# A change to a kernel

A Trainium2 kernel in raw Bass. Each change is traced through the code before it is run; then its result is given, and at the end why.

## The inputs

The reference program's inputs, by name, type and shape:

~~~text
L0_attn_x: float32 [2, 512, 512]
L0_attn_wq: float32 [512, 4096]
L0_attn_wk: float32 [512, 1024]
L0_attn_wv: float32 [512, 1024]
L0_attn_wo: float32 [4096, 512]
L0_ffn_gate_w: int32 [512, 1792]
L0_ffn_gate_z: int32 [4, 1792]
L0_ffn_gate_s: float32 [4, 1792]
L0_ffn_up_w: int32 [512, 1792]
L0_ffn_up_z: int32 [4, 1792]
L0_ffn_up_s: float32 [4, 1792]
L0_ffn_down_w: int32 [1792, 512]
L0_ffn_down_z: int32 [14, 512]
L0_ffn_down_s: float32 [14, 512]
~~~

## The kernel

This version passes the check below. Parts that the changes do not touch are left out, as marked.

~~~python
from contextlib import ExitStack
import numpy as np
import concourse.bass as bass
from concourse import mybir
F32 = mybir.dt.float32
F32R = mybir.dt.float32r
I32 = mybir.dt.int32
ALU = mybir.AluOpType
ACT = mybir.ActivationFunctionType
P = 128
BATCH, SEQ, HID = 2, 512, 512
TOK = BATCH * SEQ
KT = HID // P
# ... lines 14 to 19 stand in the diff
EPS = 1e-5
MASKED = -3.0e38
def wait(eng, sem, count):
    if isinstance(count, int) and count <= 0:
        return
    eng.wait_ge(sem, count)
def three_passes(pe, out, stat, mov, first, last, grown=False):
    pe.matmul(out, stat[1], mov[0], start=first, stop=False, skip_group_check=grown)
    pe.matmul(out, stat[0], mov[1], start=False, stop=False, skip_group_check=grown)
    return pe.matmul(out, stat[0], mov[0], start=False, stop=last, skip_group_check=grown)
class Shared:
# ... lines 31 to 33 left out
    def __init__(self, nc, ctx):
        sb = lambda name, shape, dt=F32: ctx.enter_context(nc.sbuf_tensor(name, shape, dt))
        sem = lambda name: ctx.enter_context(nc.semaphore(name))
        self.ident = sb("ident_sb", [P, P])
# ... lines 38 to 44 left out
        self.kept = sb("kept", [P, 2, GQ * P])
# ... lines 46 to 50 left out
        self.sums_in = sem("sums_in")
        self.pt_split = sem("pt_split")
        self.ps = ctx.enter_context(nc.psum_tensor("ps", [P, 8, 512], F32))
# ... lines 54 to 61 left out
        self.y_ready = sem("y_ready")
# ... lines 63 to 75 left out
    def silu(self, act, n, e):
        act.wait_ge(self.gu_ready, n * 8 + (2 * e + 1))
        wait(act, self.mid_done, n * 4 + (e - 1))
        act.activation(self.tables[:, e % 2, :], self.ps[:, 2 * (e % 2) + GATE, :], ACT.Silu).then_inc(self.silu_done, 1)
    def middle(self, dve, n, e):
        dve.wait_ge(self.gu_ready, n * 8 + (2 * e + 2))
        dve.wait_ge(self.silu_done, n * 4 + (e + 1))
        dve.tensor_tensor(self.kept[:, e % 2, :], self.tables[:, e % 2, :], self.ps[:, 2 * (e % 2) + UP, :],
                          ALU.mult).then_inc(self.mid_done, 1)
# ... lines 85 to 92 left out
class FfnWeights:
    def __init__(self, sh, weights):
        self.sh, self.weights = sh, weights
# ... lines 96 to 107 left out
    def load(self, eng, n, at, kind, ii, pair):
        sh, s = self.sh, self.ring_slot(at)
        wait(eng, sh.scaled, self.index(n, at) - sh.RING + 1)
        self.fetch(eng, s, kind, 2 * pair + ii)
    def fetch(self, eng, s, kind, blk):
        sh = self.sh
# ... lines 114 to 127 left out
    def dequantise(self, dve, n, at):
        sh, s, q = self.sh, self.ring_slot(at), at % Shared.DQ
# ... lines 130 to 132 left out
        wait(dve, sh.w_split, k - sh.DQ + 1)
        dve.tensor_tensor(sh.dq(q), w, z, ALU.subtract).then_inc(sh.zero_off, 1)
        dve.wait_ge(sh.zero_off, k + 1)
        dve.tensor_tensor(sh.dq(q), sh.dq(q), sc, ALU.mult).then_inc(sh.scaled, 1)
    def load_next(self, eng, k, kind, blk):
        sh, s = self.sh, k % Shared.RING
        wait(eng, sh.scaled, k - sh.RING + 1)
# ... lines 140 to 146 left out
    def hi(self, act, n, at, kind, ii):
        act.wait_ge(self.sh.scaled, self.index(n, at) + 1)
        act.activation(self.target(kind, ii)[0], self.sh.dq(at % Shared.DQ), ACT.Copy).then_inc(self.sh.w_hi_done, 1)
    def lo(self, pool, n, at, kind, ii):
        hi, lo = self.target(kind, ii)
        pool.wait_ge(self.sh.w_hi_done, self.index(n, at) + 1)
        pool.tensor_tensor(lo, self.sh.dq(at % Shared.DQ), hi.bitcast(F32), ALU.subtract).then_inc(self.sh.w_split, 1)
SEVEN_FROM = 1
# ... lines 155 to 158 left out
class Sums:
    STEPS = 10
    def __init__(self, nc, sh, sb):
        self.sh = sh
        self.t = sb("sum_t", [P, 4, 2, P])
        self.more = sb("sum_more", [P, 2, 2, P])
        self.hi = sb("sum_hi_part", [P, 4, 2, P], F32R)
# ... lines 166 to 169 left out
        sh = self.sh
        x = sh.xt_hi if part == 0 else sh.xt_lo
        return x[:, 2 * row:2 * row + 2, bass.ds(self.column(g) + hf * 512, P)].bitcast(F32)
    def row(self, i):
# ... lines 174 to 178 left out
        to, a, b, op, needs = (
            (t1, x(0, 0, 1), x(0, 0, 0), ALU.subtract, None),
            (first, x(1, 0, 1), x(1, 0, 0), ALU.subtract, None),
            (t1, t1, first, ALU.add, 2),
            (t3, x(0, 1, 1), x(0, 0, 1), ALU.subtract, None),
            (second, x(1, 1, 1), x(1, 0, 1), ALU.subtract, None),
# ... lines 185 to 194 left out
    def high(self, act, g, i):
        act.wait_ge(self.sh.sum_step, g * self.STEPS + ((6, 10)[i] - self.STEPS))
        act.activation(self.half(self.hi, i), self.half(self.t, i), ACT.Copy).then_inc(self.sh.sum_hi, 1)
    def low(self, pool, g, i):
# ... lines 199 to 201 left out
        pool.tensor_tensor(self.half(self.t, i).bitcast(F32R), self.half(self.t, i), self.half(self.hi, i).bitcast(F32),
                           ALU.subtract).then_inc(self.sh.sum_lo, 1)
    def store(self, eng, g):
        sh = self.sh
# ... lines 206 to 217 left out
class Seven:
# ... lines 219 to 221 left out
    def __init__(self, nc, sh, fw, sb, sem):
        self.sh, self.fw = sh, fw
        flat = lambda t: t[:, :, :, :].rearrange("p a k c -> p (a k) c").bitcast(F32)
        self.t_hi = sb("t_hi", [P, 4, 2, 512], F32R)
        pair_of = lambda which: [sb(f"seven_{which}_{part}", [P, 7, 2, P], F32R) for part in ("hi", "lo")]
# ... lines 227 to 234 left out
        self.t_lo = [sb("t_lo_first", [P, 2, 2, 512], F32R)]
# ... lines 236 to 240 left out
        sh.sums_in_sbuf = [flat(self.t_hi), flat(self.t_lo[0]), flat(self.t_lo[1])]
# ... lines 242 to 256 left out
    def row(self, kind):
# ... lines 258 to 260 left out
    def dequantise(self, dve, blk, kind):
        sh, k = self.sh, self.index_of(blk, kind)
# ... lines 263 to 270 left out
        row = self.row(kind)
        dve.tensor_tensor(row, w, z, ALU.subtract).then_inc(sh.zero_off, 1)
        dve.wait_ge(sh.zero_off, k + 1)
        dve.tensor_tensor(row, row, sc, ALU.mult).then_inc(sh.scaled, 1)
    def part(self, w, blk, first, last):
        return w[blk % 2][:, first:last + 1, :, :].rearrange("p m k c -> p (m k c)")
    def hi_up(self, act, blk):
# ... lines 278 to 280 left out
        act.activation(self.part(self.w_hi, blk, U1, U2), self.row(UP), ACT.Copy).then_inc(self.sh.w_hi_done, 1)
    def hi_gate(self, act, blk):
        act.wait_ge(self.sh.scaled, self.index_of(blk, GATE) + 1)
        act.activation(self.part(self.w_hi, blk, G2, G2), self.row(GATE)[:, 256:512], ACT.Copy).then_inc(self.sh.w_hi_done, 1)
    def hi_s(self, act, blk, i):
        act.wait_ge(self.s_made, 4 * blk + 3 + i)
        act.activation(self.part(self.w_hi, blk, S1 + 2 * i, S2 + 2 * i),
                       self.s[:, 2 * i:2 * i + 2, :].rearrange("p m c -> p (m c)"), ACT.Copy).then_inc(self.s_hi_done, 1)
    def hi_down(self, act, blk):
        act.wait_ge(self.sh.scaled, self.index_of(blk, DOWN) + 1)
        n, ii = SEVEN_FROM + blk // 2, blk % 2
        act.activation(self.fw.down_target(n, ii)[0], self.row(DOWN), ACT.Copy).then_inc(self.sh.w_hi_done, 1)
    def split(self, pool, blk, first, last, value, done):
        pool.tensor_tensor(self.part(self.w_lo, blk, first, last), value,
                           self.part(self.w_hi, blk, first, last).bitcast(F32), ALU.subtract).then_inc(done, 1)
# ... lines 296 to 299 left out
        sh, up, gate, s = self.sh, self.row(UP), self.row(GATE), self.s
# ... lines 301 to 315 left out
    def lo_down(self, pool, blk):
        k = self.index_of(blk, DOWN)
        hi, lo = self.fw.down_target(SEVEN_FROM + blk // 2, blk % 2)
        pool.wait_ge(self.sh.w_hi_done, k + 1)
        pool.tensor_tensor(lo, self.row(DOWN), hi.bitcast(F32), ALU.subtract).then_inc(self.sh.w_split, 1)
    def product(self, pe, blk, which, bank, first, token_parts):
        for kt in range(2):
            hi, lo = token_parts(kt)
# ... lines 324 to 333 left out
        sh, a = self.sh, self.A[blk % 2]
# ... lines 335 to 367 left out
    def copy(self, act, blk, i):
        act.wait_ge(self.made, 7 * blk + (self.DONE_P1, self.DONE_P6, self.DONE_P7)[i])
        wait(act, self.added, 3 * blk - (2, 0, 1)[i])
        act.activation(self.copies[:, i, :], self.bank(self.A[blk % 2]), ACT.Copy).then_inc(self.copied, 1)
    def add_up1(self, dve, blk):
        dve.wait_ge(self.made, 7 * blk + self.DONE_P2)
        dve.wait_ge(self.copied, 3 * blk + 1)
        dve.tensor_tensor(self.bank(self.B), self.bank(self.B), self.copies[:, 0, :], ALU.add).then_inc(self.added, 1)
    def add_gate2(self, dve, blk):
        dve.wait_ge(self.copied, 3 * blk + 3)
        wait(dve, self.seven_silu, 2 * blk - 1)
        dve.tensor_tensor(self.gate2[:, :], self.bank(self.C), self.copies[:, 2, :], ALU.add).then_inc(self.added, 1)
    def add_up2(self, dve, blk):
        dve.wait_ge(self.made, 7 * blk + self.DONE_P3)
        dve.tensor_tensor(self.bank(self.C), self.bank(self.C), self.copies[:, 1, :], ALU.add).then_inc(self.added, 1)
    def silu_gate2(self, act, blk):
        act.wait_ge(self.added, 3 * blk + 2)
        wait(act, self.seven_mid, 2 * blk)
        act.activation(self.sh.tables[:, 1, :], self.gate2[:, :], ACT.Silu).then_inc(self.seven_silu, 1)
    def silu_gate1(self, act, blk):
        act.wait_ge(self.made, 7 * blk + self.DONE_P4)
        wait(act, self.seven_mid, 2 * blk - 1)
        act.activation(self.sh.tables[:, 0, :], self.bank(self.A[blk % 2]), ACT.Silu).then_inc(self.seven_silu, 1)
    def middle(self, dve, blk, hf, mid_split):
# ... lines 392 to 395 left out
        dve.tensor_tensor(self.sh.kept[:, hf, :], self.sh.tables[:, hf, :], self.bank(self.C if hf else self.B),
                          ALU.mult).then_inc(self.seven_mid, 1)
def ffn_block(nc, sh, fw, x, out, sem):
    gu_ready = sh.gu_ready
    with ExitStack() as ctx:
        sb = lambda name, shape, dt=F32: ctx.enter_context(nc.sbuf_tensor(name, shape, dt))
        mid = sh.kept
        sv = Seven(nc, sh, fw, sb, sem)
        res = sv.res
        mid_hi, mid_lo, acc = sv.mid_hi, sv.mid_lo, sv.acc
        ps = sh.ps
# ... lines 407 to 423 left out
        def moves(sp):
# ... lines 425 to 430 left out
            sp.wait_ge(sv.made, 7 * (BLOCKS - 1))
            sp.wait_ge(sh.w_split, sv.index_of(BLOCKS - 1, GATE) + 1)
            sp.dma_start(res[:, :, :], x.rearrange("(t p) h -> p t h", p=P)).then_inc(res_in, 16)
            for t in range(TT):
                if t == TT - 1:
                    break
                sp.wait_ge(joined, t + 1)
                sp.dma_start(out[t * P:(t + 1) * P, :], res[:, t, :]).then_inc(stored, 16)
            for i, half in enumerate(HALVES):
                sp.wait_ge(last_joined, i + 1)
                sp.dma_start(out[(TT - 1) * P:TT * P, half], res[:, TT - 1, half]).then_inc(stored, 16)
            sp.wait_ge(stored, 16 * (TT + 1))
        def products(pe):
            def gate_up(n, e):
                ii = ORDER[e][0]
                for kind in (GATE, UP):
                    wait(pe, sh.w_split, (fw.index(n, kind) if ii else fw.index(n, kind - 3)) + 1)
                    if kind == GATE:
                        wait(pe, silu_done, n * 4 + (e - 1))
                    else:
                        wait(pe, mid_done, n * 4 + (e - 1))
                    sh.gate_up(pe, e, kind)
            def down(after, t, last=False, cols=slice(0, HID), bank=None):
# ... lines 454 to 456 left out
                pe.wait_ge(sh.w_split, fw.index(after, -3 if last else -1) + 1)
                wait(pe, acc_done, after * TT + (bank - TT - 4 + 1))
# ... lines 459 to 474 left out
        def high_parts(act):
            def hi_of_mid(n, ii, hf):
# ... lines 477 to 481 left out
                wait(act, down_ready, before)
                act.activation(mid_hi[:, place(n, ii, hf), :], mid[:, hf, :], ACT.Copy).then_inc(mid_hi_done, 1)
# ... lines 484 to 521 left out
            for t in range(TT - 1):
                act.wait_ge(acc_done, TT * (PAIRS - 1) + t + 1)
                wait(act, gated, t - 3)
                act.activation(gate_of(t), acc[:, t, :], ACT.Silu).then_inc(gate_done, 1)
            for i, half in enumerate(HALVES):
                act.wait_ge(acc_done, TT * PAIRS + i)
                wait(act, gated, TT - 4 + i)
                act.activation(gate_of(TT - 1 + i)[:, half], acc[:, TT - 1, half], ACT.Silu).then_inc(gate_done, 1)
        def low_parts(pool):
            def split_mid(n, ii, hf):
                pool.wait_ge(mid_hi_done, n * 4 + (2 * ii + hf + 1))
                q = place(n, ii, hf)
                pool.tensor_tensor(mid_lo[:, q, :], mid[:, hf, :], mid_hi[:, q, :].bitcast(F32),
                                   ALU.subtract).then_inc(mid_split, 1)
# ... lines 536 to 552 left out
            for t in range(TT - 1):
# ... lines 554 to 556 left out
                pool.tensor_tensor(res[:, t, :], acc[:, t, :], res[:, t, :], ALU.add).then_inc(joined, 1)
        def sums(dve):
            def accumulate(after, t):
# ... lines 560 to 562 left out
                else:
                    dve.tensor_tensor(acc[:, t, :], ps_down[:, t % 4, :], acc[:, t, :], ALU.add).then_inc(acc_done, 1)
            def gate(t):
                dve.wait_ge(gate_done, t + 1)
                dve.tensor_tensor(acc[:, t, :], gate_of(t), sh.y[:, t, :], ALU.mult).then_inc(gated, 1)
            sv.dequantise(dve, 0, UP)
            dve.wait_ge(sh.pt_split, NKV * BATCH * (2 * QB - 1))
# ... lines 570 to 610 left out
            for i, half in enumerate(HALVES):
                dve.wait_ge(down_ready, PAIRS * TT + i)
                dve.tensor_tensor(acc[:, t, half], ps_down[:, (t + i) % 4, half], acc[:, t, half], ALU.add).then_inc(acc_done, 1)
# ... lines 614 to 616 left out
            for i, half in enumerate(HALVES):
                dve.wait_ge(gate_done, t + i + 1)
                dve.tensor_tensor(gate_of(t + i)[:, half], gate_of(t + i)[:, half], sh.y[:, t, half], ALU.mult).then_inc(last_gated, 1)
            for i, half in enumerate(HALVES):
# ... lines 621 to 627 stand in the diff
    UNITS = NKV * BATCH
    ident, xt_hi, xt_lo, y, w_hi, w_lo = sh.ident, sh.xt_hi, sh.xt_lo, sh.y, sh.w_hi, sh.w_lo
    raw = [sh.work[:, s, :] for s in range(RING)]
    roped = sh.work[:, Shared.ROPE_AT:Shared.ROPE_AT + 2, :]
    roped_first = [sh.work[:, Shared.ROPE_AT + row, :] for row in (0, 1, -4, -3)]
# ... lines 633 to 635 left out
    SUMMED = 3
    TURN = 6
    with ExitStack() as ctx:
# ... lines 639 to 661 stand in the diff
        total = sb("total", [P, GQ])
        waited = sb("waited", [P, 1])
        preload = sb("preload", [P, 2])
        inv = sb("inv", [P, GQ])
# ... lines 666 to 677 stand in the diff
        ident_ld = sem("ident_ld")
        stat_done = sem("stat_done")
        var_done = sem("var_done")
# ... lines 681 to 689 left out
        table_in = sem("table_in")
# ... lines 691 to 696 left out
        v_hi_done = sem("v_hi_done")
        sin_done = sem("sin_done")
        cos_done = sem("cos_done")
# ... lines 700 to 706 stand in the diff
        probs_ready = sem("probs_ready")
        pt_ready = sem("pt_ready")
        kept_done = sem("kept_done")
# ... lines 710 to 712 left out
        o_hi_done = sem("o_hi_done")
        idle_in = sem("idle_in")
        o_split = sem("o_split")
        y_ready = sh.y_ready
        y_added = sem("y_added")
# ... lines 718 to 722 left out
        def windows(j):
            return range(0 if j else 1, 2)
        def parts(unit, j):
            return unit * (2 * QB - 1) + (2 * j - 1 if j else 0)
        def in_loop(g):
            return not isinstance(g, int)
        def load_weight(eng, g, p):
            s = p % RING
            wait(eng, w_split, g * NPIECE + (p - RING + 1))
            if p >= WO_:
                src = wo[bass.ds(g * (GQ * P) + (p - WO_) * P, P), :]
                dst = raw[s][:, :]
            else:
                w, col = (wk, g * P) if p == K_ else (wv, g * P) if p == V_ else (wq, g * (GQ * P) + (p - Q_) * P)
# ... lines 737 to 742 stand in the diff
                return flat(w_hi), flat(w_lo)
            half = (g & 1) * (GQ * HID)
            at = bass.ds(half + (p - WO_) * HID, HID)
            return wo_hi[:, at], wo_lo[:, at]
        def weight_hi(act, g, p):
            act.wait_ge(raw_in[p % RING], g * 32 + (p // RING + 1) * 16)
            act.activation(split_target(g, p)[0], raw[p % RING][:, :], ACT.Copy).then_inc(w_hi_done, 1)
        def weight_lo(pool, g, p):
            pool.wait_ge(w_hi_done, g * NPIECE + (p + 1))
            hi, lo = split_target(g, p)
            pool.tensor_tensor(lo, raw[p % RING][:, :], hi.bitcast(F32), ALU.subtract).then_inc(w_split, 1)
# ... lines 754 to 760 left out
        def row_of(unit, b, i):
            return roped_first[i % 4] if isinstance(unit, int) and unit == 0 else roped[:, (5 * b + i) % 2, :]
# ... lines 763 to 768 left out
        def first_unit(g, b):
            return isinstance(g, int) and (g, b) == (0, 0)
# ... lines 771 to 774 left out
        def moves(sp):
            def load_x(tiles):
                for t in tiles:
                    sp.dma_start(xin[:, t, :], x[t * P:(t + 1) * P, :]).then_inc(x_in[t], 16)
            load_x(range(0, GROUP, 2))
            for p in range(2):
                load_weight(sp, 0, p)
# ... lines 782 to 788 stand in the diff
            def body(g, last):
                if not last:
                    for p in range(NPIECE):
                        load_weight(sp, g + 1, p)
                if in_loop(g):
                    made_sums.store(sp, g)
            over_heads(sp, body)
            sp.wait_ge(sh.sums_out, (NKV - 2) * 32)
            sp.wait_ge(w_split, NKV * NPIECE)
            for at in range(-2, 0):
                fw.load(sp, 0, at, *FIRST[at + 2], 0)
            for at, (kind, ii, pair) in enumerate(IN_BODY[:EARLY_LOADS]):
                if at == 1:
                    sp.wait_ge(y_ready, (NKV - 1) * TT)
                    for i in range(2):
                        Sums.load(sp, sh, 1 + i, 1, slice(4 * i, 4 * i + 4))
                if at == 3:
                    sp.wait_ge(scores_ready, UNITS * QB - QB)
                    Sums.load(sp, sh, 0, 0, slice(0, 8))
                fw.load(sp, 0, at, kind, ii, pair)
        def products(pe):
            def project(g, unit, b, k):
                wait(pe, w_split, g * NPIECE + (k + 1))
                wait(pe, proj_drained, unit * PROJ + (k - 2 if k >= 3 else FREE[b][k]))
                for t in range(KT):
                    cols = slice(b * SEQ, (b + 1) * SEQ)
                    last = three_passes(pe, bank(b, k), (w_hi[:, k, t, :], w_lo[:, k, t, :]),
                                        (xt_hi[:, t, cols], xt_lo[:, t, cols]), t == 0, t == KT - 1)
                last.then_inc(proj_ready, 1)
            def turn_v(unit, b):
                if isinstance(unit, int) and unit == 0:
                    pe.wait_ge(v_drained, 1)
                else:
                    pe.wait_ge(proj_drained, unit * PROJ + TURN)
# ... lines 823 to 838 stand in the diff
                    last = pe.transpose(ps_pt[:, h * P:(h + 1) * P], probs[:, h, :], ident[:, :])
                last.then_inc(pt_ready, 1)
            def weigh_values(n, unit, b, j):
                pe.wait_ge(proj_drained, unit * PROJ + PROJ)
                wait(pe, o_split, n)
                for i, w in enumerate(windows(j)):
                    pe.wait_ge(pt_split, parts(unit, j) + (i + 1))
                    v = [t[:, b, j - 1 + w, :] for t in (v_hi, v_lo)]
                    last = three_passes(pe, ps_o[:, :], v, (pt_hi[:, w, :], pt_lo[:, w, :]), i == 0, w == 1)
                last.then_inc(o_ready, 1)
            def project_out(g, b, j):
                if (b, j) == (0, 0):
                    if isinstance(g, int) and g == 0:
                        return
                    owner = g + 1
                else:
                    owner = g
                    wait(pe, w_split, g * NPIECE + NPIECE)
# ... lines 857 to 865 stand in the diff
                for t in range(group * GROUP, (group + 1) * GROUP):
                    pe.wait_ge(xn_done, t + 1)
                    for k in range(KT):
                        last = pe.transpose(ps[:, t, k * P:(k + 1) * P], xin[:, t, k * P:(k + 1) * P], ident[:, :])
                    last.then_inc(turned, 1)
            def ffn_product(e, kind, ks=range(KT)):
                if ks[0] == 0:
                    pe.wait_ge(sh.w_split, fw.index(0, kind if ORDER[e][0] else kind - 2) + 1)
                    if e == 0:
                        pe.wait_ge(proj_drained, UNITS * PROJ - (1 if kind == GATE else 0))
                    if (e, kind) == (1, UP):
                        pe.wait_ge(kept_done, UNITS * (2 * QB - 1))
# ... lines 878 to 908 left out
            def body(g, last):
                for b in range(2):
# ... lines 911 to 913 left out
                    for j in range(QB):
# ... lines 915 to 928 left out
                        elif not ahead:
                            ffn_product(1, GATE, range(2) if j < QB - 1 else range(2, KT))
                        project_out(g, b, j)
                        if last and b == 0 and j == QB - 1:
                            ffn_product(0, GATE)
                        if not ahead and j == QB - 1:
                            ffn_product(1, UP, range(2))
                        weigh_values(n, unit, b, j)
                        if not ahead and j == QB - 1:
                            ffn_product(1, UP, range(2, KT))
                        if ahead and j < QB - 1 and after(g, b, j):
                            project(gn, un, bn, after(g, b, j))
# ... lines 941 to 962 stand in the diff
                for h in range(GQ):
                    act.activation(probs[:, h, :], probs[:, h, :], ACT.Copy, scale=inv[:, h:h + 1]).then_inc(probs_ready, 1)
            def hi_of_probs(unit, j):
# ... lines 966 to 974 stand in the diff
                act.activation(root[:, cols], var[:, cols], ACT.Sqrt).then_inc(root_done, 1)
            def hi_of_x(group):
                for t in range(group * GROUP, (group + 1) * GROUP):
                    act.wait_ge(turned, t + 1)
                    act.activation(xt_hi[:, :, t * P:(t + 1) * P],
                                   ps[:, t, :].rearrange("p (k c) -> p k c", k=KT), ACT.Copy).then_inc(xt_hi_done, 1)
            for t in range(1, TT, 2):
                act.dma_start(xin[:, t, :], x[t * P:(t + 1) * P, :]).then_inc(x_in[t], 16)
                if t == GROUP - 1:
                    act.dma_start(ident[:, :], ident_in).then_inc(ident_ld, 16)
            def centre(group):
                for t in range(group * GROUP, (group + 1) * GROUP):
                    act.activation(xin[:, t, :], xin[:, t, :], ACT.Identity, scale=-1.0, bias=mv[:, t, 0:1]).then_inc(centred, 1)
            def scale(group):
                act.wait_ge(newton, 5 * (group + 1))
                for t in range(group * GROUP, (group + 1) * GROUP):
                    act.wait_ge(centred, t - group * GROUP + 1)
                    act.activation(xin[:, t, :], xin[:, t, :], ACT.Copy, scale=rstd[:, t:t + 1]).then_inc(xn_done, 1)
# ... lines 993 to 1008 left out
            act.activation(v_t[:, :], bank(0, V_), ACT.Copy).then_inc(v_drained, 1)
# ... lines 1010 to 1016 left out
            def body(g, last):
                for b in range(2):
# ... lines 1019 to 1021 left out
                    for j in range(QB):
# ... lines 1023 to 1035 left out
                        if ahead and j == QB - 1:
# ... lines 1037 to 1042 left out
                            hi_of_roped(un, bn, before(g, b, j))
                        if not last and j == QB - 1:
                            hi_of_roped(unit + 2, b, 0)
# ... lines 1046 to 1052 stand in the diff
                            for p in SPLIT_AT[b, j]:
                                if p < WO_:
                                    act.wait_ge(proj_ready, (g * 2 + 1) * PROJ + (p + 1))
                                else:
                                    wait(act, y_ready, g * 8)
                                weight_hi(act, g + 1, p)
            over_heads(act, body)
            act.wait_ge(proj_drained, UNITS * PROJ)
            for e in range(EARLY_MIDDLES):
                sh.silu(act, 0, e)
# ... lines 1063 to 1070 stand in the diff
                    pool.tensor_tensor(pt_lo[:, w, :], kept[:, w, :], pt_hi[:, w, :].bitcast(F32),
                                       ALU.subtract).then_inc(pt_split, 1)
            def sum_of_roped(i):
                pool.wait_ge(sin_done, 2 * i + 2)
                pool.wait_ge(proj_drained, i + 1)
                pool.tensor_tensor(roped_first[i % 4], roped_first[i % 4], direct[:, i % 2, :], ALU.add).then_inc(rope_sum, 1)
# ... lines 1077 to 1122 left out
        def sums(dve):
# ... lines 1124 to 1130 left out
            def variance(group):
                c = slice(group * GROUP, (group + 1) * GROUP)
                dve.wait_ge(var_done, GROUP * (group + 1) + group)
                dve.tensor_scalar(var[:, c], mv[:, c, 1], EPS, None, ALU.add).then_inc(var_done, 1)
            def normed(group):
# ... lines 1136 to 1140 left out
                dve.tensor_tensor(r2[:, c], r0[:, c], r0[:, c], ALU.mult).then_inc(newton, 1)
                dve.wait_ge(newton, done + 2)
                dve.tensor_tensor(corr[:, c], r2[:, c], var[:, c], ALU.mult).then_inc(newton, 1)
                dve.wait_ge(newton, done + 3)
                a, k = (-0.5, 1.5) if group == 0 else (0.5, -1.5)
                dve.tensor_scalar(r2[:, c], corr[:, c], a, k, ALU.mult, ALU.add).then_inc(newton, 1)
                dve.wait_ge(newton, done + 4)
                dve.tensor_tensor(rstd[:, c], r0[:, c], r2[:, c], ALU.mult).then_inc(newton, 1)
# ... lines 1149 to 1151 left out
                for t in range(group * GROUP, (group + 1) * GROUP):
                    dve.tensor_scalar(xin[:, t, :], xin[:, t, :], mv[:, t, 0:1], rstd[:, t:t + 1],
                                      ALU.subtract, ALU.mult).then_inc(xn_done, 1)
            def lo_of_x(group):
                for t in range(group * GROUP, (group + 1) * GROUP):
                    dve.wait_ge(xt_hi_done, t + 1)
                    dve.tensor_tensor(xt_lo[:, :, t * P:(t + 1) * P], ps[:, t, :].rearrange("p (k c) -> p k c", k=KT),
                                      xt_hi[:, :, t * P:(t + 1) * P].bitcast(F32), ALU.subtract).then_inc(xt_done, 1)
# ... lines 1160 to 1162 left out
            def lo_of_v(unit, b):
                dve.wait_ge(v_hi_done, unit + 1)
                dve.tensor_tensor(v_lo[:, b, :, :], bank(b, TURN).rearrange("p (t c) -> p t c", t=QB),
                                  v_hi[:, b, :, :].bitcast(F32),
                                  ALU.subtract).then_inc(proj_drained, 2 if isinstance(unit, int) and unit == 0 else 1)
            def rope_first(i):
                half, at = P // 2, bank(0, i)
                dve.wait_ge(proj_ready, i + 1)
                wait(dve, rope_split, i - 3)
                dve.tensor_tensor(roped_first[i % 4][0:half, :], at[half:P, :], sin[half:P, :], ALU.mult).then_inc(sin_done, 1)
                dve.tensor_tensor(roped_first[i % 4][half:P, :], at[0:half, :], sin[0:half, :], ALU.mult).then_inc(sin_done, 1)
                wait(dve, rope_sum, i - 1)
                dve.tensor_tensor(direct[:, i % 2, :], at, cos[:, :], ALU.mult).then_inc(proj_drained, 1)
            def rope(unit, b, i, between=None):
                half, at, to = P // 2, bank(b, i), row_of(unit, b, i)
                rows = 4 if isinstance(unit, int) and unit == 0 else 2
                dve.wait_ge(proj_ready, unit * PROJ + (i + 1))
                wait(dve, rope_split, unit * 5 + (i + 1 - rows))
                dve.tensor_tensor(to[0:half, :], at[half:P, :], sin[half:P, :], ALU.mult).then_inc(sin_done, 1)
                dve.tensor_tensor(to[half:P, :], at[0:half, :], sin[0:half, :], ALU.mult).then_inc(sin_done, 1)
                if between is not None:
                    invert(between)
                dve.wait_ge(sin_done, unit * 10 + (2 * i + 2))
# ... lines 1186 to 1215 stand in the diff
                tile = (4 * b + j - 1) % TT
                if isinstance(g, int) and (g, b, j) == (0, 0, 1):
                    dve.wait_ge(y_zeroed, 1)
                dve.wait_ge(y_ready, g * 8 + (4 * b + j))
                if isinstance(g, int) and g == 0 and tile < TT - 1:
                    dve.tensor_copy(y[:, tile, :], ps_y).then_inc(y_added, 1)
# ... lines 1222 to 1234 stand in the diff
                rope_first(i)
            for i in range(SUMMED, 5):
# ... lines 1237 to 1243 stand in the diff
                for b in range(2):
                    ahead = not (last and b == 1)
                    unit = g * 2 + b
                    un, bn = (g * 2 + 1, 1) if b == 0 else (g * 2 + 2, 0)
                    for j in range(QB):
                        n = g * 8 + (4 * b + j)
# ... lines 1250 to 1256 stand in the diff
                        if ahead and j == QB - 1:
                            lo_of_v(un, bn)
                        if more and not early:
# ... lines 1260 to 1264 left out
                        if not last and j == QB - 1:
                            rope(unit + 2, b, 0)
                        if last:
                            for at in FFN_AT.get((b, j), ()):
# ... lines 1269 to 1275 stand in the diff
            over_heads(dve, body)
        return moves, products, high_parts, low_parts, sums
def build(nc, a, out):
    with ExitStack() as ctx:
        sh = Shared(nc, ctx)
        x = a["L0_attn_x"].rearrange("b s h -> (b s) h")
        fw = FfnWeights(sh, [a[f"L0_ffn_{m}_{v}"] for m in ("gate", "up", "down") for v in "wzs"])
# ... lines 1283 to 1289 stand in the diff
                attention[0](sp)
                ffn[0](sp)
            @block.tensor
# ... lines 1293 to 1295 left out
            @block.scalar
# ... lines 1297 to 1299 left out
            @block.gpsimd
# ... lines 1301 to 1303 left out
            @block.vector
# ... lines 1305 to 1307 left out
def shape_constants():
    half = P // 2
    inv_freq = (np.float32(10000.0) ** (-np.arange(half, dtype=np.float32) / np.float32(half))).astype(np.float32)
    angle = inv_freq[:, None] * np.arange(SEQ, dtype=np.float32)[None, :]
    scale = float(P) ** -0.25
# ... lines 1313 to 1323 stand in the diff
    import concourse.bacc as bacc
    from concourse.bass_utils import run_bass_kernel_spmd
    nc = bacc.Bacc("TRN2", target_bir_lowering=False, num_devices=1, dynamic_dma_scratch_size=8192)
    arrays = {name: np.ascontiguousarray(a) for name, a in inputs.items()}
# ... lines 1328 to 1330 left out
    out = nc.dram_tensor("out", (BATCH, SEQ, HID), F32, kind="ExternalOutput").ap()
# ... lines 1332 to 1334 left out
~~~

## The check

Each version is built for the chip and then run in the instruction-level simulator with its race detector on. The run must end, and the outputs must be finite and agree with the reference within bounds. A version can fail by a data race, a semaphore race, a deadlock, NaN or inf, wrong values, a read of memory that it has not written, or a refusal by the build. The simulator fills memory that was never written with NaN and refuses most reads of bytes that still belong to an earlier tile.

## Change 1, to the kernel above

~~~diff
--- before.py
+++ after.py
@@ -14,6 +14,8 @@
 TT = TOK // P
 QB = SEQ // P
 NKV, GQ = 8, 4
+QG = 32
+NG = P // QG
 INTER = 1792
 NI = INTER // P
 PAIRS = NI // 2
@@ -621,7 +623,7 @@
                 dve.wait_ge(last_gated, i + 1)
                 dve.tensor_tensor(res[:, t, half], gate_of(t + i)[:, half], res[:, t, half], ALU.add).then_inc(last_joined, 1)
         return moves, products, high_parts, low_parts, sums
-def attention_block(nc, sh, fw, x, wq, wk, wv, wo, cos_in, sin_in, causal_in, keep_in, ident_in, sem):
+def attention_block(nc, sh, fw, x, wq, wk, wv, wo, cos_in, sin_in, shown_in, absent_in, keep_in, ident_in, sem):
     K_, Q_, V_, WO_ = 0, 1, 5, 6
     NPIECE = 10
     RING = 5
@@ -639,23 +641,24 @@
         sb = lambda name, shape, dt=F32: ctx.enter_context(nc.sbuf_tensor(name, shape, dt))
         q_hi, q_lo = [], []
         for b in range(BATCH):
-            q_hi.append(sb(f"q_hi{b}", [P, GQ, SEQ], F32R))
-            q_lo.append(sb(f"q_lo{b}", [P, GQ, SEQ], F32R))
+            q_hi.append(sb(f"q_hi{b}", [P, SEQ // QG, GQ, QG], F32R))
+            q_lo.append(sb(f"q_lo{b}", [P, SEQ // QG, GQ, QG], F32R))
         v_t = sb("v_t", [P, SEQ])
         v_hi = sb("v_hi", [P, 2, QB, P], F32R)
         v_lo = sb("v_lo", [P, 2, QB, P], F32R)
         probs = sb("probs", [P, GQ, P])
-        o_hi = sb("o_hi", [P, 2, GQ, P], F32R)
-        o_lo = sb("o_lo", [P, 2, GQ, P], F32R)
-        k_hi = sb("k_hi", [P, 2, SEQ], F32R)
-        k_lo = sb("k_lo", [P, 2, SEQ], F32R)
+        o_hi = sb("o_hi", [P, GQ, P], F32R)
+        o_lo = sb("o_lo", [P, GQ, P], F32R)
+        k_hi = sb("k_hi", [P, 2, P + SEQ], F32R)
+        k_lo = sb("k_lo", [P, 2, P + SEQ], F32R)
         pt_hi = sb("pt_hi", [P, 2, GQ * P], F32R)
         pt_lo = sb("pt_lo", [P, 2, GQ * P], F32R)
         wo_hi = sb("wo_hi", [P, 2 * GQ * HID], F32R)
         wo_lo = sb("wo_lo", [P, 2 * GQ * HID], F32R)
         cos, sin = sh.tables[:, 0, :], sh.tables[:, 1, :]
         kept = sh.kept
-        causal = sb("causal_sb", [P, P])
+        shown = sb("shown_sb", [P, 2, QG])
+        absent = sb("absent_sb", [P, NG, P])
         keep = sb("keep_sb", [P, 2, P])
         made_sums = Sums(nc, sh, sb)
         neg_max = sb("neg_max", [P, GQ])
@@ -666,12 +669,15 @@
         stats = sb("stats", [P, TT, 6])
         mv = sb("mv", [P, TT, 2])
         var, root, r0, r2, corr, rstd = (sb(name, [P, TT]) for name in ("var", "root", "r0", "r2", "corr", "rstd"))
-        idle = q_hi[1][:, 0, :]
+        idle = q_hi[1][:, 0:GQ, :, :].rearrange("p t h c -> p (t h c)")
         IDLE_PRODUCTS = 22
         ps = sh.ps
         ps_proj = ps[:, 0:3, :]
         ps_pt = ps[:, 3, :]
-        ps_score = ps[:, 4:6, :].rearrange("p a (h w c) -> p (a h) w c", h=2, w=2)
+        ps_score = ps[:, 4:6, :].rearrange("p a (g c) -> p (a g) c", g=2)
+        FOLD = (0, QG)
+        folded_scores = lambda g: ps_score[:, g, FOLD[g % 2]:FOLD[g % 2] + P]
+        both_parities = [ps_score[:, e::2, FOLD[e]:FOLD[e] + P] for e in range(2)]
         ps_o = ps[:, 6, :]
         ps_y = ps[:, 7, :]
         x_in = [sem(f"x_in{t}") for t in range(TT)]
@@ -700,7 +706,9 @@
         rope_hi = sem("rope_hi")
         rope_split = sem("rope_split")
         scores_ready = sem("scores_ready")
+        pad_done = sem("pad_done")
         folded = sem("folded")
+        absent_done = sem("absent_done")
         max_done = sem("max_done")
         exp_done = sem("exp_done")
         inv_done = sem("inv_done")
@@ -737,6 +745,14 @@
                 src = w[:, bass.ds(col, P)].rearrange("(k p) c -> p k c", p=P)
                 dst = raw[s][:, :].rearrange("p (k c) -> p k c", k=KT)
             eng.dma_start(dst, src).then_inc(raw_in[s], 16)
+        def rope_target(b, i):
+            if i == 0:
+                return k_hi[:, b, P:], k_lo[:, b, P:]
+            return q_hi[b][:, :, i - 1, :], q_lo[b][:, :, i - 1, :]
+        def o_by_group(o):
+            return o.rearrange("p h (g c) -> p g h c", g=NG)
+        def by_group(row, i):
+            return row if i == 0 else row.rearrange("p (t c) -> p t c", c=QG)
         def split_target(g, p):
             if p < WO_:
                 flat = lambda w: w[:, p, :, :].rearrange("p k c -> p (k c)")
@@ -782,7 +798,8 @@
             load_x(range(GROUP, TT, 2))
             sp.dma_start(cos[:, :], cos_in).then_inc(table_in, 16)
             sp.dma_start(sin[:, :], sin_in).then_inc(table_in, 16)
-            sp.dma_start(causal[:, :], causal_in).then_inc(table_in, 16)
+            sp.dma_start(shown[:, :, :], shown_in).then_inc(table_in, 16)
+            sp.dma_start(absent[:, :, :], absent_in).then_inc(table_in, 16)
             sp.dma_start(keep[:, :, :], keep_in).then_inc(table_in, 16)
             for p in range(2, NPIECE):
                 load_weight(sp, 0, p)
@@ -823,16 +840,16 @@
                 for t in range(QB):
                     last = pe.transpose(bank(b, TURN)[:, t * P:(t + 1) * P], v_t[:, t * P:(t + 1) * P], ident[:, :])
                 last.then_inc(proj_ready, 1)
-            def scores(n, unit, b, j, heads=range(GQ)):
-                wait(pe, exp_done, n * GQ)
-                w0 = windows(j)[0]
-                for h in heads:
-                    wait(pe, rope_split, unit * 5 + (h + 2))
-                    q = [t[b][:, h, j * P:(j + 1) * P] for t in (q_hi, q_lo)]
-                    k = [t[:, b, (j - 1 + w0) * P:(j + 1) * P] for t in (k_hi, k_lo)]
-                    last = three_passes(pe, ps_score[:, h, w0:2, :].rearrange("p w c -> p (w c)"), q, k, True, True)
-                    if h == GQ - 1:
-                        last.then_inc(scores_ready, 1)
+            def scores(n, unit, b, j):
+                wait(pe, exp_done, n * NG)
+                wait(pe, rope_split, unit * 5 + 5)
+                if isinstance(n, int) and n == 0:
+                    pe.wait_ge(pad_done, 2)
+                for g in range(NG):
+                    q = [t[b][:, NG * j + g, :, :].rearrange("p h c -> p (h c)") for t in (q_hi, q_lo)]
+                    k = [t[:, b, j * P + g * QG:(j + 1) * P + (g + 1) * QG] for t in (k_hi, k_lo)]
+                    last = three_passes(pe, ps_score[:, g, 0:P + QG], q, k, True, True)
+                last.then_inc(scores_ready, 1)
             def turn_probs(n):
                 for h in range(GQ):
                     pe.wait_ge(probs_ready, n * GQ + (h + 1))
@@ -857,9 +874,8 @@
                 n = g * 8 + (4 * b + j)
                 pe.wait_ge(o_split, n)
                 wait(pe, y_added, n - 1)
-                par = (j - 1) % 2
                 for h in range(GQ):
-                    last = three_passes(pe, ps_y[:, :], (o_hi[:, par, h, :], o_lo[:, par, h, :]),
+                    last = three_passes(pe, ps_y[:, :], (o_hi[:, h, :], o_lo[:, h, :]),
                                         split_target(owner, WO_ + h), h == 0, h == GQ - 1)
                 last.then_inc(y_ready, 1)
             def turn_x(group):
@@ -941,22 +957,24 @@
             over_heads(pe, body)
             project_out(NKV - 1, 1, QB)
         def high_parts(act):
-            def rope_target(b, i):
-                return (k_hi[:, b, :], k_lo[:, b, :]) if i == 0 else (q_hi[b][:, i - 1, :], q_lo[b][:, i - 1, :])
             def hi_of_roped(unit, b, i):
                 if isinstance(unit, int) and unit == 0 and i < SUMMED:
                     act.wait_ge(rope_sum, i + 1)
                 else:
                     act.wait_ge(proj_drained, unit * PROJ + (i + 1))
-                act.activation(rope_target(b, i)[0], row_of(unit, b, i), ACT.Copy).then_inc(rope_hi, 1)
+                act.activation(rope_target(b, i)[0], by_group(row_of(unit, b, i), i), ACT.Copy).then_inc(rope_hi, 1)
             def hi_of_v(unit, b):
                 act.wait_ge(proj_ready, unit * PROJ + PROJ)
                 act.activation(v_hi[:, b, :, :], bank(b, TURN).rearrange("p (t c) -> p t c", t=QB),
                                ACT.Copy).then_inc(v_hi_done, 1)
+            def by_key(block, g):
+                return block.rearrange("p (a c) -> p a c", a=2)[:, ::-1, :] if g in (1, 2) else block
+            def in_halves(block, g):
+                return block.rearrange("p (a c) -> p a c", a=2) if g in (1, 2) else block
             def exps(n):
-                act.wait_ge(max_done, n + 1)
+                act.wait_ge(max_done, 2 * n + 2)
                 for h in range(GQ):
-                    act.activation(probs[:, h, :], ps_score[:, h, 1, :], ACT.Exp, bias=neg_max[:, h:h + 1],
+                    act.activation(in_halves(probs[:, h, :], h), by_key(folded_scores(h), h), ACT.Exp, bias=neg_max[:, h:h + 1],
                                    accum_out=total[:, h:h + 1]).then_inc(exp_done, 1)
             def normalise(n):
                 act.wait_ge(inv_done, n + 1)
@@ -966,9 +984,9 @@
                 for i, w in enumerate(windows(j)):
                     act.wait_ge(kept_done, parts(unit, j) + (i + 1))
                     act.activation(pt_hi[:, w, :], kept[:, w, :], ACT.Copy).then_inc(pt_hi_done, 1)
-            def hi_of_o(n, j):
+            def hi_of_o(n):
                 act.wait_ge(o_ready, n + 1)
-                act.activation(o_hi[:, j % 2, :, :], ps_o.rearrange("p (h c) -> p h c", h=GQ), ACT.Copy).then_inc(o_hi_done, 1)
+                act.activation(o_by_group(o_hi), ps_o.rearrange("p (g h c) -> p g h c", g=NG, h=GQ), ACT.Copy).then_inc(o_hi_done, 1)
             def root_of_var(group):
                 cols = slice(group * GROUP, (group + 1) * GROUP)
                 act.wait_ge(var_done, TT // 2 * (group + 1) + group + 1)
@@ -1046,7 +1064,7 @@
                         if last:
                             for at in FFN_AT.get((b, j), ()):
                                 fw.hi(act, 0, at, *fw.piece(at))
-                        hi_of_o(n, j)
+                        hi_of_o(n)
                         if last and (b, j) == FFN_BEHIND:
                             fw.hi(act, 0, -2, *fw.piece(-2))
                         if not last:
@@ -1063,8 +1081,8 @@
         def low_parts(pool):
             def lo_of_roped(unit, b, i):
                 pool.wait_ge(rope_hi, unit * 5 + (i + 1))
-                hi, lo = (k_hi[:, b, :], k_lo[:, b, :]) if i == 0 else (q_hi[b][:, i - 1, :], q_lo[b][:, i - 1, :])
-                pool.tensor_tensor(lo, row_of(unit, b, i), hi.bitcast(F32), ALU.subtract).then_inc(rope_split, 1)
+                hi, lo = rope_target(b, i)
+                pool.tensor_tensor(lo, by_group(row_of(unit, b, i), i), hi.bitcast(F32), ALU.subtract).then_inc(rope_split, 1)
             def lo_of_probs(unit, j):
                 for i, w in enumerate(windows(j)):
                     pool.wait_ge(pt_hi_done, parts(unit, j) + (i + 1))
@@ -1186,30 +1204,35 @@
                 dve.tensor_tensor(at, at, cos[:, :], ALU.mult).then_inc(cos_done, 1)
                 dve.wait_ge(cos_done, unit * 5 + (i + 1 - SUMMED))
                 dve.tensor_tensor(to, at, to, ALU.add).then_inc(proj_drained, 1)
-            def fold_and_max(n, j):
+            def fold_and_max(n, unit, j):
                 dve.wait_ge(scores_ready, n + 1)
                 dve.memset(waited[:, :], 0.0)
-                own = ps_score[:, :, 1, :]
-                over_h = lambda m: m.unsqueeze(1).broadcast_to([P, GQ, P])
-                if j:
-                    dve.copy_predicated(own, over_h(causal[:, :]).bitcast(I32), ps_score[:, :, 0, :]).then_inc(folded, 1)
-                else:
-                    dve.tensor_tensor(own, own, over_h(causal[:, :]), ALU.add).then_inc(folded, 1)
-                dve.wait_ge(folded, n + 1)
-                dve.tensor_reduce(neg_max[:, :], own, mybir.AxisListType.X, ALU.max, negate=True).then_inc(max_done, 1)
+                over_g = lambda m: m.unsqueeze(1).broadcast_to([P, NG // 2, QG])
+                dve.copy_predicated(ps_score[:, 0::2, 0:QG], over_g(shown[:, 0, :]).bitcast(I32),
+                                    ps_score[:, 0::2, P:P + QG]).then_inc(folded, 1)
+                dve.copy_predicated(ps_score[:, 1::2, P:P + QG], over_g(shown[:, 1, :]).bitcast(I32),
+                                    ps_score[:, 1::2, 0:QG]).then_inc(folded, 1)
+                dve.wait_ge(folded, 2 * n + 2)
+                if j == 0:
+                    for e in range(2):
+                        dve.tensor_tensor(both_parities[e], both_parities[e], absent[:, e::2, :], ALU.add).then_inc(absent_done, 1)
+                    dve.wait_ge(absent_done, 2 * unit + 2)
+                for e in range(2):
+                    dve.tensor_reduce(neg_max[:, e::2], both_parities[e], mybir.AxisListType.X, ALU.max,
+                                      negate=True).then_inc(max_done, 1)
             def invert(n):
                 dve.wait_ge(exp_done, n * GQ + GQ)
                 dve.reciprocal(inv[:, :], total[:, :]).then_inc(inv_done, 1)
             def unfold(n, unit, j):
                 dve.wait_ge(pt_ready, n + 1)
+                grouped = lambda t: t.rearrange("p (g h c) -> p g h c", g=NG, h=GQ)
                 for w in windows(j):
-                    dve.tensor_tensor(kept[:, w, :].rearrange("p (h c) -> p h c", h=GQ),
-                                      ps_pt.rearrange("p (h c) -> p h c", h=GQ),
-                                      keep[:, w, :].unsqueeze(1).broadcast_to([P, GQ, P]), ALU.mult).then_inc(kept_done, 1)
-            def lo_of_o(n, j):
+                    seen = keep[:, w, :].rearrange("p (g c) -> p g c", g=NG).unsqueeze(2).broadcast_to([P, NG, GQ, QG])
+                    dve.tensor_tensor(grouped(kept[:, w, :]), grouped(ps_pt), seen, ALU.mult).then_inc(kept_done, 1)
+            def lo_of_o(n):
                 dve.wait_ge(o_hi_done, n + 1)
-                dve.tensor_tensor(o_lo[:, j % 2, :, :], ps_o.rearrange("p (h c) -> p h c", h=GQ),
-                                  o_hi[:, j % 2, :, :].bitcast(F32), ALU.subtract).then_inc(o_split, 1)
+                dve.tensor_tensor(o_by_group(o_lo), ps_o.rearrange("p (g h c) -> p g h c", g=NG, h=GQ),
+                                  o_by_group(o_hi).bitcast(F32), ALU.subtract).then_inc(o_split, 1)
             def add_y(g, b, j):
                 if isinstance(g, int) and (g, b, j) == (0, 0, 0):
                     return
@@ -1222,13 +1245,15 @@
                 else:
                     dve.tensor_tensor(y[:, tile, :], ps_y, y[:, tile, :], ALU.add).then_inc(y_added, 1)
             dve.memset(idle.bitcast(F32), 1.0).then_inc(idle_in, 1)
+            for t in (k_hi, k_lo):
+                dve.memset(t[:, :, 0:P].bitcast(F32), 0.0).then_inc(pad_done, 1)
             statistics(range(0, GROUP))
             variance(0)
             normed(0)
             lo_of_x(0)
             statistics(range(GROUP, TT))
             variance(1)
-            dve.wait_ge(table_in, 64)
+            dve.wait_ge(table_in, 80)
             rope_first(0)
             normed(1)
             for i in range(1, SUMMED):
@@ -1237,7 +1262,7 @@
                 rope(0, 0, i)
             lo_of_x(1)
             lo_of_v(0, 0)
-            fold_and_max(0, 0)
+            fold_and_max(0, 0, 0)
             invert(0)
             rope(1, 1, 0)
             def body(g, last):
@@ -1250,7 +1275,7 @@
                         more = ahead or j < QB - 1
                         unfold(n, unit, j)
                         if more:
-                            fold_and_max(n + 1, (j + 1) % QB)
+                            fold_and_max(n + 1, unit + (j + 1) // QB, (j + 1) % QB)
                         early = first_unit(g, b) and j < QB - 1 and left(g, b, j)
                         if ahead and j < QB - 1 and left(g, b, j):
                             rope(un, bn, left(g, b, j), n + 1 if early else None)
@@ -1269,7 +1294,7 @@
                                 dve.wait_ge(rope_split, UNITS * 5)
                                 fw.dequantise(dve, 0, at)
                         add_y(g, b, j)
-                        lo_of_o(n, j)
+                        lo_of_o(n)
                         if last and (b, j) == FFN_BEHIND:
                             dve.wait_ge(rope_split, UNITS * 5 - 1)
                             fw.dequantise(dve, 0, -2)
@@ -1283,7 +1308,7 @@
         sem = lambda name: ctx.enter_context(nc.semaphore(name))
         ffn = ffn_block(nc, sh, fw, x, out.rearrange("b s h -> (b s) h"), sem)
         attention = attention_block(nc, sh, fw, x, a["L0_attn_wq"], a["L0_attn_wk"], a["L0_attn_wv"], a["L0_attn_wo"],
-                                    a["rope_cos"], a["rope_sin"], a["causal"], a["keep"], a["ident"], sem)
+                                    a["rope_cos"], a["rope_sin"], a["shown"], a["absent"], a["keep"], a["ident"], sem)
         with nc.Block() as block:
             @block.sync
             def _(sp):
@@ -1313,11 +1338,23 @@
     cos, sin = np.cos(angle) * np.float32(scale), np.sin(angle) * np.float32(scale)
     q, c = np.arange(P)[:, None], np.arange(P)[None, :]
     own = q <= c
+    qq, cc = np.arange(QG)[:, None], np.arange(QG)[None, :]
+    last = cc <= qq
+    absent = np.full((GQ, QG, NG, NG, QG), np.float32(MASKED))
+    for g in range(NG):
+        for blk in range(NG):
+            tile_blk = (blk + g + g % 2) % NG
+            if tile_blk < g:
+                absent[:, :, g, blk, :] = 0.0
+            elif tile_blk == g:
+                absent[:, :, g, blk, :] = np.where(last, np.float32(0.0), np.float32(MASKED))
+    absent = absent.reshape(P, NG, P)
     return {
         "ident": np.eye(P, dtype=np.float32),
         "rope_cos": np.concatenate([cos, cos]),
         "rope_sin": np.concatenate([sin, -sin]),
-        "causal": np.where(c > q, np.float32(MASKED), np.float32(0.0)).astype(np.float32),
+        "shown": np.tile(np.stack([last, ~last], axis=1), (GQ, 1, 1)).astype(np.float32),
+        "absent": absent.astype(np.float32),
         "keep": np.stack([~own, own], axis=1).astype(np.float32),
     }
 def kernel(**inputs):
~~~

### Trace

1. The diff, in order.
 - `QG = 32` and `NG = 4` are added, and `causal_in` becomes `shown_in, absent_in`.
 - q becomes `[P, 16, 4, 32]`, o loses its parity axis, k gains 128 pad columns, and `causal` becomes `shown` and `absent`.
 - `idle` is reshaped, and `ps_score` in banks 4 and 5 becomes four 256-column groups with `folded_scores` and `both_parities`.
 - `pad_done` and `absent_done` are new semaphores, and `rope_target` and `by_group` become shared helpers.
 - One more table DMA is issued, and the wait becomes 80.
 - `scores` runs per query group, and `project_out` drops `par`.
 - `exps` waits for `2 * n + 2` and permutes halves. `hi_of_o` and `lo_of_o` regroup columns.
 - `fold_and_max`, `unfold`, the pad memsets and the host constants change.

2. Is the new score window right? Padded k columns `j*P + g*QG` to `(j+1)*P + (g+1)*QG` are 160 wide. At j=0, g=0 they are 0..159, at j=1, g=2 they are 192..351, and at j=3, g=3 they are 480..639 of 640. With query = base+c and key = base-128+m, validity is c < m <= c+128. Even groups copy columns 128..159 into 0..31 where `cc <= qq`. Odd groups copy 0..31 into 128..159 where it is false. Both select exactly the valid key.

3. Is the key order right after folding? Even g holds tile block `(blk+g)%4` and odd g holds `(blk+g+1)%4`. This gives identity for g=0 and 3, and a rotation by two blocks for g=1 and 2, which `by_key` undoes. `absent` uses the same formula. At j=0, g=2, blocks 2 and 3 are tile blocks 0 and 1 and stay visible, block 0 is triangular, and block 1 is masked. The values agree.

4. Do the counts agree? Each block makes two `folded` increments, waited as `2 * n + 2`: 2, then 4, and 128 at n=63. `max_done` follows the same count. `absent_done` gives two per unit: 2 at unit 0, 32 at unit 15. Crossing a unit passes `unit + (j + 1) // QB`, hence the next unit. Five table DMAs make 80. `exp_done` is four per block, as NG = GQ = 4. Closed.

5. Who writes the new bytes before their first read? The pads come from two DVE memsets, and `pe.wait_ge(pad_done, 2)` precedes the first scores. Rope writes only `P:`, so the pads survive. Each group writes 0..159, and the folded ranges 0..127 and 32..159 lie inside. Two score groups share a bank, but they run one after the other; the Trainium skill's PSUM page says `first_mm` clears bits and not data, so finished group 0 survives group 1. Closed.

6. Does single-buffered o race? `project_out` for o(n-1) is issued on PE before `weigh_values(n)`, whose last matmul increments `o_ready`. ACT overwrites o only at `o_ready >= n + 1`. The Trainium skill's TensorE page says matmuls start and complete in program order, so the reads are over. The low half follows `o_hi_done`. Closed.

7. Are operands and regrouping legal? Regrouped o and `seen` have three free dimensions. `unfold` maps query to g*32+c, and o returns to head-major order. The reversed slice `[:, ::-1, :]` and `o.rearrange` called on the tensor itself are builder matters the printed lines do not settle. `scores` replaces ordered per-head waits with the last of them, 5 per unit, adding no cycle. Callers are left out.

8. What else depends on the allocation sizes? `ffn_block` allocates inside `with ExitStack() as ctx` and returns after that context closes; `attention_block` then allocates from the same base above `Shared`. FFN tensors therefore overlay attention tensors, and some FFN loads run during attention. Relative offsets in bytes per partition, before the change: four q tensors end at 32768, `v_t` at 34816, v parts at 43008, `probs` at 45056, o parts at 53248, k parts at 61440, pt parts at 69632. `wo_hi` is 69632..86015 and `wo_lo` 86016..102399.

9. After the change o takes 4096 instead of 8192, ending at 49152. k takes 10240 instead of 8192, ending at 59392. pt ends at 67584. Thus `wo_hi` is 67584..83967 and `wo_lo` 83968..100351, both moved down by 2048. Overall space does not grow: -4096+2048-512+256+2048 = -256.

10. Which early FFN access relies on that position? `sp.wait_ge(y_ready, (NKV - 1) * TT)` waits for 56, then `Sums.load(sp, sh, 1 + i, ...)` uses `sh.sums_in_sbuf`, whose entries 1 and 2 are `t_lo[0]` and `t_lo[1]`. `t_lo_first` is 2*2*512*4 = 8192 bytes. At 56, the output products for heads 0..6 are complete. The storage this retires is the even `wo` half, offset `(g & 1) * (GQ * HID)` = 0, also 8192 bytes. Head 7 uses the odd half until `y_ready` reaches 64.

11. Could the overlay tolerate a shift? The 8192-byte load area fits an 8192-byte retired half with no slack. `t_hi`, 16384 bytes at offset 0, similarly matches `q_hi0` plus `q_lo0` and is loaded after `scores_ready` 60, when batch 0 scores are done. Lines 227 to 240 hide the exact t_lo offset, so it is inferred from the y_ready guard and the passing layout: 69632 for an area in `wo_hi` half 0.

12. With that offset, `t_lo_first` still covers 69632..77823, because FFN allocations did not change. New `wo_hi` half 0 is 67584..75775 and half 1 starts at 75776. The DMA overlaps 75776..77823, 2048 bytes of head 7's first output weight. An area in `wo_lo` half 0 at 86016..94207 would overlap its new odd half from 92160 likewise. PE still reads those bytes for blocks 56..63, and `y_ready >= 56` orders none of these later reads.

13. The attention arithmetic and handshakes close. The decisive concern is the moved overlay: a DMA guarded only for the even half can write live odd-half weights. An access conflict is expected before any value comparison. The hidden offset and the builder's handling of the reversed view leave uncertainty.

Verdict before the run: it fails with a data race (chance of passing: 24 in 100).

### Result

The version failed with a data race.

~~~text
RaceCondition: Single-core race (core 0)
READ(wo_hi) without proper synchronization with prior op WRITE(t_lo_first) that updates sums_in to 16, but this READ only waited on sums_in >= 0. The prior op is SDMA packets on HWDGE queue of SP (qSPDynamicHW) engines 0,1,2,3,4,5,6,7,8,9,10,11,12,13,14,15 (#110 on engine 0).
Prior Instruction I-202 :  SP DMACopy wait:S[y_ready]>=56 out=[dt.float32@t_lo_first_set:[[2048, 128], [512, 4], [1, 128]]] in=[dt.float32@sums_lo_set+1024:[[8192, 128], [128, 4], [1, 128]]] queue=qSPDynamicHW mode=Copy oob_is_err=True cce_op=AluOpType.bypass single_packet=False ant_dge_precooked=True  update:S[sums_in]+=16
Current Instruction I-2041 :  PE Matmult wait:S[y_added]>=56 out=[dt.float32@ps_set+3584:[[4096, 128], [1, 512]]] in=[dt.float32r@wo_hi_set+2048:[[4096, 128], [1, 512]], dt.float32r@o_lo_set:[[512, 128], [1, 128]]] start_tensor_calc=True stop_tensor_calc=False tile_size=(128, 128) tile_position=(0, 0) 
~~~

## Trying a fix

Step 12: I-202 writes `t_lo_first` while I-2041, which waits for `y_added` 56, reads `wo_hi_set+2048`, the start of head 7's odd half. The repair must put 2048 bytes back before `wo_hi`; `absent` is exactly that size, and before `pt_hi` it also restores the pt offsets.

~~~diff
--- before.py
+++ after.py
@@ -652,4 +652,5 @@
         k_hi = sb("k_hi", [P, 2, P + SEQ], F32R)
         k_lo = sb("k_lo", [P, 2, P + SEQ], F32R)
+        absent = sb("absent_sb", [P, NG, P])
         pt_hi = sb("pt_hi", [P, 2, GQ * P], F32R)
         pt_lo = sb("pt_lo", [P, 2, GQ * P], F32R)
@@ -659,5 +660,4 @@
         kept = sh.kept
         shown = sb("shown_sb", [P, 2, QG])
-        absent = sb("absent_sb", [P, NG, P])
         keep = sb("keep_sb", [P, 2, P])
         made_sums = Sums(nc, sh, sb)
~~~

k ends at 59392, `absent` at 61440 and pt at 69632, so `wo_hi` and `wo_lo` return to 69632 and 86016, and the even halves match the loads again. The space total stays as in the failing version. `absent` is last read at block 60, before the old `k_lo` bytes there retired. Remaining risks are the moved k parts, later tensors 256 bytes lower than in the original, and a late fault that the first one hid. Chance of passing: 85 in 100.

The patched version passed the check.

The run confirms that with `absent` ahead of `pt_hi` the race is gone and no other fault shows; the patched version was not run on a chip. This cures the fault by layout, adds no wait and gives up no part of the change. In the cause, "must put 2048 bytes back" is too strong: a load that waited for head 7's reads would also order these two accesses. That "the even halves match the loads again" rests on left-out lines. The same hunk puts `wo_lo` back; no other place to mend shows.

## Why change 1 failed

The rule comes from the message together with the code: a load into a reused area needs an ordering, here its wait, that covers every earlier access to its bytes. Before the change, the `y_ready` guard gave that cover because the DMA's bytes lay in the even half of `wo_hi`, whose readers it retires. Only the order and sizes of the allocations kept them there. A chip would be exposed too (not run), since the DMA can replace live weights with sums.

The trace in hindsight. The trace's forecast was right. Steps 8 to 12 decided it by the allocation sums and the `y_ready` guard. Step 12 is too wide for the DMA in the message in "The DMA overlaps 75776..77823, 2048 bytes": those are bytes of the tensor `t_lo_first`. I-202 writes 128 of each 512 floats, so on the trace's own base its overlap is 75776..76287, 512 bytes per partition. Step 11's "no slack" likewise holds for the whole tensor and not for I-202, whose last write ends 6656 bytes in. Whether `Sums.load` issues further DMAs into the other columns stands in lines left out.

Step 11 rested on left-out lines for the position of `t_lo_first`; the message confirms the alias and fits that base. The similar overlap in `wo_lo` stays an inference, since the message does not name it. The builder accepted the reversed view, as the program reached the race detector.

To carry over. When a resized tensor precedes others in an allocation that overlays another scope's tensors, recompute the later offsets and check that each early load's wait still covers every reader of the bytes it now lands on.
